# A change to a kernel

A Trainium2 kernel in raw Bass. Each change is traced through the code before it is run; then its result is given, and at the end why.

## The inputs

From the reference program:

~~~python
kernel_name = 'mk_seq_preln_d1_jaxref_r8_9fd931'
~~~

The reference program's inputs, by name, type and shape:

~~~text
L0_attn_x: float32 [16, 256, 128]
L0_attn_W_kv: float32 [128, 32]
L0_attn_g_kv: float32 [32]
L0_attn_W_kdec: float32 [32, 128]
L0_attn_W_vdec: float32 [32, 128]
L0_attn_W_q: float32 [128, 64]
L0_attn_W_qdec: float32 [64, 128]
L0_attn_W_krope: float32 [128, 512]
L0_attn_W_qrope: float32 [64, 512]
L0_attn_W_o: float32 [128, 128]
L0_ffn_phi_w: float32 [2048, 128]
L0_ffn_phi_b: float32 [2048]
L0_ffn_expert_w: float32 [64, 128, 128]
L0_ffn_expert_b: float32 [64, 128]
~~~

## The kernel

This version passes the check below. Parts that the changes do not touch are left out, as marked.

~~~python
import concourse.bass as bass
from concourse import mybir
from contextlib import ExitStack
F32 = mybir.dt.float32
F32R = mybir.dt.float32r
BF16 = mybir.dt.bfloat16
F16 = mybir.dt.float16
ALU = mybir.AluOpType
ACT = mybir.ActivationFunctionType
AX = mybir.AxisListType
BATCH, T, D = 16, 256, 128
HEADS, HD, ROPE = 16, 8, 32
QR, KVR = 64, 32
# ... lines 14 to 16 left out
NS = EXPERTS * SLOTS
HALF, HALF_E = NS // 2, EXPERTS // 2
TILES = BATCH * T // 128
# ... lines 20 to 23 left out
CHUNK = 512
STEPS = BATCH * T // CHUNK
NCH = NS // 128
def wait(eng, sem, value):
    if isinstance(value, int) and value <= 0:
        return
    eng.wait_ge(sem, value)
class Chain:
    def __init__(self, eng, sem):
        self.eng, self.sem, self.per, self.n, self.base = eng, sem, None, 0, 0
# ... lines 34 to 37 left out
    def link(self, ins, meanwhile=None):
# ... lines 39 to 45 left out
def layer_kernel(nc, x, w_qkv, w_k, w_q, w_kcv, w_qc, g_kv, w_o, phi_t, phi_b, exp_w, exp_b,
                 c_ident, c_rope, c_mask, c_ones, c_same, c_dshift, c_cshift, c_expert,
                 content_d, rope_d, max_d, out):
    with ExitStack() as stack:
        def sb(name, shape, dt=F32):
            return stack.enter_context(nc.sbuf_tensor(name, shape, dt))
        x2 = sb("x2", [128, TILES, D])
# ... lines 53 to 55 left out
        ident = sb("ident", [128, 128])
        raw = sb("raw", [128, NS])
# ... lines 58 to 66 left out
        mcT, yt, shift_c, same, mc = attention_and_dispatch(
            nc, stack, x, w_qkv, w_k, w_q, w_kcv, w_qc, g_kv, w_o, phi_t, phi_b, exp_w, exp_b,
            c_ident, c_rope, c_mask, c_same, c_dshift, c_cshift, c_expert, content_d, rope_d, x2,
            xn2, xT2h, xT2l, ident, raw, high, low, e, md, mdT, den, rden, even)
        combine(nc, x2, even, xT2h, xT2l, ident, raw, high, low, mcT, yt, shift_c, same, mc, out)
def attention_and_dispatch(nc, outer, x, w_qkv, w_k, w_q, w_kcv, w_qc, g_kv, w_o, phi_t, phi_b,
                           exp_w, exp_b, c_ident, c_rope, c_mask, c_same, c_dshift, c_cshift,
                           c_expert, content_d, rope_d, x2, xn2, xT2h, xT2l, ident, raw, high, low,
                           e, md, mdT, den_d, rden_d, even):
    with ExitStack() as stack, ExitStack() as first:
# ... lines 77 to 80 left out
        def sem(name):
            return stack.enter_context(nc.semaphore(name))
# ... lines 83 to 86 left out
        wkh, wkl, wqh, wql = high[:, 0:1024], low[:, 0:1024], high[:, 1024:], low[:, 1024:]
        gain = sb("gain", [128, 1])
        wqkv = sb("wqkv", [128, QR + KVR])
        wlh, wll = sb("wlh", [128, 2 * QR + KVR], F32R), sb("wll", [128, 2 * QR + KVR], F32R)
        wqch, wqcl = sb("wqch", [128, 128], F32R), sb("wqcl", [128, 128], F32R)
# ... lines 92 to 114 left out
        cf = sb("cf", [128, 2 * T])
        ch, cl = sb("ch", [128, 2 * T], F16), sb("cl", [128, 2 * T], F16)
        qs = [sb(f"qs{i}", [128, HEADS, T], F16) for i in range(2)]
        ks = [sb(f"ks{i}", [128, HEADS, T], F16) for i in range(2)]
# ... lines 119 to 139 left out
        thT = later("thT", [128, 2, 4, 128])
        st, mo = later("st_d", [128, 8, 6]), later("mo_d", [128, 8, 2])
        sv, power_d = later("sv_d", [128, 2, 8]), later("power_d", [128, 8])
        sr, nb_d = later("sr_d", [128, 2, 8]), later("nb_d", [128, 2, 8])
        score = pb("score", [128, 4, 512])
        sums = pb("sums", [128, 1024])
        acc, proj = sums[:, 0:512], sums[:, 512:1024]
        pre, post = pb("pre", [128, 512]), pb("post", [128, 512])
# ... lines 148 to 153 stand in the diff
        first_loaded, loaded, x_first = sem("first_loaded"), sem("weights_loaded"), sem("x_first")
# ... lines 155 to 160 stand in the diff
        c_set, weights_ready = sem("chain_setup"), sem("weights_ready")
        c_ln1, mom1, rstd1_ready, nb1_ready = (sem("chain_ln1"), sem("moments1"), sem("rstd1"),
                                               sem("nb1"))
        c_ln2, mom2, rstd2_ready, nb2_ready = (sem("chain_ln2"), sem("moments2"), sem("rstd2"),
                                               sem("nb2"))
        var_ready, var2_ready, skv_ready = sem("var_ready"), sem("var2_ready"), sem("skv_ready")
        xn_ready, xT_ps, xTh_ready, xTl_ready = (sem("xn_ready"), sem("xT_ps"), sem("xTh_ready"),
                                                 sem("xTl_ready"))
# ... lines 169 to 172 left out
        proj_done, proj_read = sem("proj_done"), sem("proj_read")
# ... lines 174 to 216 left out
            sem("x_ps"), sem("sx_ready"), sem("th_ready"), sem("th_ps"), sem("thT_ready"),
            sem("d_y_ps"), sem("d_y_ready"))
        xs = raw
        TILE_STEPS = 2 * TILES + 3
        WITH = [(LAST - 1, 2), (LAST - 1, 6), (LAST - 1, 7)] + [(LAST, s) for s in range(8)]
        def tile_at(k, s):
            return WITH.index((k, s)) if (k, s) in WITH else None
        def made(u, lag):
# ... lines 225 to 231 stand in the diff
                step(k, k % 2, {lead: 0 <= k + lead < BATCH for lead in range(-3, 4)})
        def weighed(s):
            return (-1, s + 2) if s < 6 else (0, s - 6)
        LATE = ()
        def unit_heads(u):
            for e in range(2):
                g = 2 * (u % 2) + e
                yield g, e, 8 * (u // 4) + 2 * g + (u // 2) % 2
        CONTENT = 4
        PHI_AT = [(BATCH - 2, 5), (BATCH - 2, 7), (BATCH - 1, 1), (BATCH - 1, 3)]
        def phi_chunk(k, s):
            return PHI_AT.index((k, s)) if (k, s) in PHI_AT else None
        CHUNKS = [(0, 0), (0, 1), (1, 0), (1, 1), None, (0, 2), (0, 3), (1, 2), (1, 3)]
        AT_SLOT = [(1, 5), (1, 6), (1, 7), (1, 8), (2, 0), (2, 1), (2, 2), (2, 3)]
        with nc.Block() as block:
# ... lines 247 to 258 stand in the diff
                    sp.dma_start(craw[64 * i:64 * i + 64, 0, :], w_qc).then_inc(loaded, 16)
                for half in range(2):
                    sp.dma_start(wo[64 * half:64 * half + 64, :],
                                 w_o.rearrange("(g e c) n -> e g c n", g=GROUPS, e=2)[half]
                                 ).then_inc(loaded, 16)
                sp.dma_start(x2[:, 4:10, :], x_v[:, 4:10, :]).then_inc(x_rest, 16)
                sp.dma_start(x2[:, 10:, :], x_v[:, 10:, :]).then_inc(x_rest, 16)
                def step(k, par, has):
# ... lines 267 to 270 left out
                    def send(p, half, side, buf, part, sent):
                        sp.dma_start(rope_at(p, side, part)[half].rearrange("r g n -> g r n"),
                                     buf[:, :]).then_inc(sent, 16)
                    def send_hi(b, p, half, side):
                        wait(sp, rope_hi, 4 * b + 2 * half + side + 1)
                        send(p, half, side, rh[side], 0, hi_out[side])
                    def send_lo(b, p, half, side):
                        wait(sp, rope_lo, 4 * b + 2 * half + side + 1)
                        send(p, half, side, rl[side], 1, lo_out[side])
                    def fetch(b, p, half):
                        heads = slice(8 * half, 8 * half + 8)
                        arrived = stack_in[half][p]
                        for side, dst, rows in ((0, ks[p], ((0, 64), (32,))),
                                                (1, qs[p], ((0, 32), (64,)))):
                            for part, out_done in ((0, hi_out), (1, lo_out)):
                                wait(sp, out_done[side], 16 * (2 * b + half + 1))
                                src = rope_at(p, side, part)[half]
                                for r in rows[part]:
                                    sp.dma_start(dst[r:r + 32, heads, :].rearrange(
                                                     "p h t -> p (h t)"),
                                                 src.rearrange("r g n -> r (g n)")
                                                 ).then_inc(arrived, 16)
                        wait(sp, content_out, 32 * (b + 1))
                        for side, dst, parts in ((0, ks[p], (0, 1, 0)), (1, qs[p], (0, 0, 1))):
                            for i, part in enumerate(parts):
                                src = content_d[p, part].rearrange("p n -> (p n)").rearrange(
                                        "(s e d n) -> s e d n", s=2, e=2, d=HD)[1 - side, half]
                                sp.dma_start(dst[96 + 8 * i:104 + 8 * i, heads, :].rearrange(
                                                 "p h t -> p (h t)"),
                                             src).then_inc(arrived, 16)
                    if has[1]:
                        send_lo(k + 1, nxt, 0, 0)
                        send_hi(k + 1, nxt, 0, 1)
                        wait(sp, content_lo, k + 2)
                        for part, buf in ((0, ch), (1, cl)):
                            sp.dma_start(content_d[nxt, part].rearrange("p n -> (p n)").rearrange(
# ... lines 307 to 310 left out
                        if k == -1:
                            sp.wait_ge(filled, 2)
                            sp.wait_ge(filled_late, 2)
                        wait(sp, st_done, 8 * (k - 1) + 4)
# ... lines 315 to 317 left out
                    if has[1]:
                        send_hi(k + 1, nxt, 1, 1)
                        send_lo(k + 1, nxt, 1, 1)
                        wait(sp, st_done, 8 * k)
# ... lines 322 to 324 left out
                    if k == 0:
                        sp.wait_ge(weights_ready, 1)
                        sp.dma_start(raw[:, :], phi_t).then_inc(phi_in, 16)
                        sp.dma_start(bias[:, :], phi_b.unsqueeze(0)).then_inc(phi_in, 16)
                    if k == BATCH:
                        sp.wait_ge(phi_ps, 4)
                        sp.dma_start(raw[0:ROWS, HALF:], c_dshift).then_inc(shift_in, 16)
                steps(step)
                sp.wait_ge(xT2l_ready, BATCH)
                sp.dma_start(same[:, :], c_same).then_inc(c_in, 16)
                sp.dma_start(rawc[:, :], c_cshift).then_inc(c_in, 16)
                sp.dma_start(ew[:, :, :], exp_w.rearrange("n d h -> d n h")).then_inc(ew_in, 16)
                by_place = exp_b.rearrange("(c i) h -> i c h", i=4)
                for i in range(4):
                    sp.dma_start(eb[32 * i:32 * i + 32, :, :], by_place[i].unsqueeze(0)
                                 .broadcast_to([32, NCH, D])).then_inc(eb_in, 16)
                sp.wait_ge(shift_in, 16)
            @block.gpsimd
            def _(pool):
# ... lines 344 to 349 left out
                for n, (place, value) in enumerate(fills):
                    pool.memset(place, value).then_inc(zeroed, 1)
                    pool.wait_ge(zeroed, n + 1)
# ... lines 353 to 361 left out
                def step(k, par, has):
                    def inverse_root(dst, src, ready, done, turn):
                        wait(pool, ready, turn)
                        pool.tensor_tensor(dst[:, :], src[:, :], power[:, :],
# ... lines 366 to 376 left out
                    def add(b, side, half):
                        turn = 4 * b + 2 * half + side
                        wait(pool, proj_read, 9 * b + (5 * half + 2 * side + 2))
# ... lines 380 to 383 left out
                    def rest(b, side, half):
# ... lines 385 to 387 left out
                        pool.tensor_tensor(rl[side][:, :], rot[side][:, :], rh[side][:, :],
                                           ALU.subtract).then_inc(rope_lo, 1)
                    if k == -2:
                        pool.wait_ge(cast, 3)
                        pool.memset(differ[0:1, 0:127], -1.0).then_inc(zeroed, 1)
                        pool.memset(pairs(ks[1]), MINUS_ONES).then_inc(filled_late, 1)
                        pool.memset(pairs(qs[1]), 0.0).then_inc(filled_late, 1)
                        pool.wait_ge(filled_late, 2)
                    for s in range(8):
# ... lines 397 to 411 left out
                        if s == 1 and has[1]:
                            wait(pool, content_hi, k + 2)
                            wait(pool, content_out, 32 * (k + 1))
                            pool.tensor_tensor(cl[:, :], cf[:, :], ch[:, :],
                                               ALU.subtract).then_inc(content_lo, 1)
# ... lines 417 to 432 left out
                for u in range(len(WITH), TILE_STEPS):
                    tile(u)
                for half in range(2):
                    pool.wait_ge(sv_ready, half + 1)
                    pool.tensor_tensor(sr[:, half, :], sv[:, half, :], power_d[:, :],
                                       ALU.pow).then_inc(sr_ready, 1)
            @block.scalar
# ... lines 440 to 458 stand in the diff
                    for i in range(2):
                        act.activation(mask[:, i, :], maskf[:, :], ACT.Copy).then_inc(cast, 1)
                def tile(u):
                    if u == 0:
                        act.wait_ge(shift_in, 16)
                        act.activation(shift, raw[0:ROWS, HALF:], ACT.Copy).then_inc(d_cast, 1)
                    if made(u, 1):
# ... lines 466 to 468 left out
                        act.activation(mdT[:, b, :], turn_md, ACT.Copy).then_inc(mdT_ready, 1)
# ... lines 470 to 473 left out
                        if u > TILES:
                            t = u - 1 - TILES
                            act.wait_ge(mc_ps, t + 1)
                            act.activation(mcT[:, 128 * t:128 * t + 128], turn_mc,
                                           ACT.Copy).then_inc(mcT_ready, 1)
                def step(k, par, has):
# ... lines 480 to 489 left out
                    def rotary_hi(b, side, half):
# ... lines 491 to 493 left out
                        act.activation(rh[side][:, :], rot[side][:, :],
                                       ACT.Copy).then_inc(rope_hi, 1)
                    def maxima_out(b, p, half):
# ... lines 497 to 499 left out
                        act.activation(mT[half][:, :], max_at[half][:, :],
                                       ACT.Copy).then_inc(mT_ready, 1)
                        wait(act, mT_ready, turn + 1)
                        act.dma_start(qs[p][120:121, 8 * half:8 * half + 8, :],
                                      mT[half][:, :]).then_inc(m_in, 16)
                    def normalise(dst, b, scale, shift, ready, done):
                        wait(act, ready, b + 1)
                        for i in range(2):
                            ins = act.activation(dst(i), x2[:, 2 * b + i, :], ACT.Identity,
                                                 bias=shift[:, i:i + 1], scale=scale[:, i:i + 1])
                        ins.then_inc(done, 1)
                    for s in range(8):
                        if s == 4 and has[0]:
                            maxima_out(k, par, 0)
# ... lines 514 to 520 stand in the diff
                            act.activation(accs[:, :], acc[:, :], ACT.Copy).then_inc(accs_ready, 1)
                        exps(s)
                        if s == 0 and has[-1]:
                            maxima_out(k - 1, 1 - par, 1)
                        if s == 0 and has[1]:
                            wait(act, proj_read, 9 * (k + 1) + CONTENT + 1)
                            wait(act, content_out, 32 * (k + 1))
                            act.activation(ch[:, :], cf[:, :], ACT.Copy).then_inc(content_hi, 1)
                        if s == slot(k, 0) and has[-2]:
                            wait(act, oT_ps, k - 1)
                            wait(act, y_ps, k - 2)
                            act.activation(outT[:, :], post[:, 0:T],
                                           ACT.Copy).then_inc(outT_ready, 1)
                        if s == 0 and has[1]:
                            rotary_hi(k + 1, 1, 0)
                        if s == 1 and has[2]:
# ... lines 537 to 539 left out
                            act.activation(xTh[:, :], pre[:, 0:T], ACT.Copy).then_inc(xTh_ready, 1)
                        if k == -2 and s == 1:
                            prepare()
                        if s == 3 and has[1]:
                            rotary_hi(k + 1, 0, 1)
                        if s == 3 and has[2]:
                            wait(act, lat_ps, k + 3)
                            wait(act, proj_done, 9 * (k + 1))
                            act.activation(lq[par][:, :], pre[:, T:2 * T],
                                           ACT.Copy).then_inc(qh_ready, 1)
# ... lines 550 to 557 left out
                        if s == 5 and has[2]:
# ... lines 559 to 561 left out
                            for i in range(2):
                                ins = act.activation(
                                    kvn[:, i], lat[:, KVR * i:KVR * i + KVR].unsqueeze(1)
                                    .broadcast_to([128, 4, KVR]), ACT.Copy,
# ... lines 566 to 569 left out
                        if s == 6 and has[2]:
                            wait(act, kvT_ps, k + 3)
                            wait(act, v_ps, k + 1)
                            act.activation(lkv[par][:, :], pre[:, 0:T],
                                           ACT.Copy).then_inc(kvh_ready, 1)
                        if s == slot(k, 6) and has[-2]:
                            wait(act, xT2_ps, k - 1)
                            act.activation(xT2h[:, T * (k - 2):T * (k - 1)], post[:, 0:T],
                                           ACT.Copy).then_inc(xT2h_ready, 1)
                        if s == 7 and has[1]:
                            wait(act, v_ps, k + 2)
                            wait(act, pv_done, 4 * k)
                            for c in range(2):
                                ins = act.activation(
                                    vp[1 - par][:, :, c, :, 16 * c:16 * c + 8],
                                    pre[:, T:].rearrange("p (i c h d) -> p i c h d", i=2, c=2,
                                                         h=8)[:, :, c], ACT.Copy)
                            ins.then_inc(v_ready, 1)
                        if s == 7 and has[2]:
                            rotary_hi(k + 2, 0, 0)
                        j = phi_chunk(k, s)
                        if j is not None:
                            act.wait_ge(phi_ps, j + 1)
                            act.activation(high[:, 512 * j:512 * j + 512], proj[:, :],
                                           ACT.Copy).then_inc(high_ready, 1)
# ... lines 595 to 600 stand in the diff
                steps(step)
                for u in range(len(WITH), TILE_STEPS):
                    tile(u)
                act.wait_ge(c_in, 32)
                act.activation(shift_c[:, :], rawc[:, :], ACT.Copy).then_inc(shift_cast, 1)
                def tanh(g):
                    half = g // 2
                    act.wait_ge(sx_ready, half + 1)
# ... lines 609 to 615 left out
                def turned(g):
                    act.wait_ge(th_ps, g + 1)
                    wait(act, d_y_ps, g - 1)
                    act.activation(thT[:, g % 2].rearrange("p i t -> p (i t)"),
                                   turned_bank(g), ACT.Copy).then_inc(thT_ready, 1)
# ... lines 621 to 631 left out
                    exp0(c)
                tanh(2)
                exp0(4)
                tanh(3)
                turned(2)
                exp0(5)
                turned(3)
                for c in range(6, NCH):
# ... lines 640 to 648 stand in the diff
                                                             e=2, c=2)
                        dst = cgain[:, part, :].rearrange(
                            "p (e d g c) -> p e d g c" if part == 0 else "p (c e g d) -> p c e g d",
                            e=2, g=GROUPS, c=2)
                        for c in range(2):
                            at = (slice(None),) * 4 + (c,) if part == 0 else (slice(None), c)
                            ins = dve.tensor_scalar(dst[at], src[at], gain[:, 0:1],
                                                    float(KVR) ** 0.5, ALU.mult, ALU.mult)
                    setup.link(ins)
                    setup.link(dve.tensor_copy(wkcv[:, :, :], cgain[:, :, :]))
# ... lines 659 to 673 stand in the diff
                        if made(u, 2):
                            dve.wait_ge(den_sum, u - 1)
                            wait(dve, scaled, u - 3)
                            dve.reciprocal(rden_d[:, u % 2, :], den_d[:, :]).then_inc(e_sums, 1)
                    if made(u, 0):
                        lg = logits_of(u)
                        dve.wait_ge(lg_done, u + 1)
                        wait(dve, md_ps, u)
# ... lines 682 to 731 left out
                def step(k, par, has):
# ... lines 733 to 744 left out
                                              mx[:, half, 2, :], ALU.max).then_inc(mx_ready, 1)
                    def rotate(s):
                        lead, m = AT_SLOT[s]
                        if not has[lead]:
                            return
                        b, (side, c) = k + lead, CHUNKS[m]
                        wait(dve, proj_done, 9 * b + m + 1)
# ... lines 752 to 758 stand in the diff
                            ins = dve.bn_stats(stats[:, i, :], x2[:, 2 * b + i, :])
                        ins.then_inc(chain, 1)
                    def moments_of(b, stats, chain, moments, passed, var, done):
                        wait(dve, chain, b + 1)
                        for i in range(2):
                            ins = dve.bn_aggr(moments[:, i, :], stats[:, i, :])
                        ins.then_inc(passed, 1)
# ... lines 766 to 772 left out
                    for s in range(8):
# ... lines 774 to 786 left out
                        if s == 0 and has[0]:
                            maxima(s)
                        if s == 3 and has[-2]:
                            moments_of(k - 2, stats2, c_ln2, moments2, mom2, var2, var2_ready)
                        rotate(s)
                        if s == 1 and has[2]:
                            wait(dve, xTh_ready, k + 3)
# ... lines 794 to 801 stand in the diff
                            dve.tensor_tensor(x2[:, at, :], post[:, T:].rearrange(
                                                  "p (i d) -> p i d", i=2), x2[:, at, :],
                                              ALU.add).then_inc(x2_ready, 1)
                            wait(dve, x2_ready, k - 1)
                            stats_of(k - 2, stats2, c_ln2)
                        if s == 3 and has[2]:
                            wait(dve, qh_ready, k + 3)
                            wait(dve, ssum_ready, k + 3)
                            dve.tensor_tensor(lq[par][64:128, :], pre[64:128, T:2 * T],
                                              lq[par][64:128, :].bitcast(F32),
# ... lines 812 to 817 stand in the diff
                            if k + 3 < 2:
                                dve.wait_ge(x_first, 16)
                            else:
                                dve.wait_ge(x_rest, 32)
                            stats_of(k + 3, stats, c_ln1)
                            moments_of(k + 3, stats, c_ln1, moments, mom1, var, var_ready)
                        if s == 6 and has[2]:
                            wait(dve, kvh_ready, k + 3)
                            dve.tensor_tensor(lkv[par][64:128, :], pre[64:128, 0:T],
                                              lkv[par][64:128, :].bitcast(F32),
                                              ALU.subtract).then_inc(kvl_ready, 1)
                        if s == slot(k, 6) and has[-2]:
                            wait(dve, xT2h_ready, k - 1)
                            at = slice(T * (k - 2), T * (k - 1))
                            dve.tensor_tensor(xT2l[:, at], post[:, 0:T], xT2h[:, at].bitcast(F32),
                                              ALU.subtract).then_inc(xT2l_ready, 1)
                        if s == 7 and has[3]:
                            shift_of(nb, moments, rstd, rstd1_ready, k + 4, nb1_ready)
                        j = phi_chunk(k, s)
                        if j is not None:
                            dve.wait_ge(high_ready, j + 1)
                            at = slice(512 * j, 512 * j + 512)
                            dve.tensor_tensor(low[:, at], proj[:, :], high[:, at].bitcast(F32),
                                              ALU.subtract).then_inc(low_ready, 1)
                        u = tile_at(k, s)
# ... lines 843 to 854 stand in the diff
                slot_moments(1)
                dve.wait_ge(eb_in, 64)
                def by_slot(g):
                    dve.wait_ge(d_y_ps, g + 1)
                    dve.tensor_tensor(yt[:, 4 * g:4 * g + 4, :],
                                      sums[:, 512 * (g % 2):512 * (g % 2) + 512].rearrange(
                                          "p (i h) -> p i h", i=4), eb[:, 4 * g:4 * g + 4, :],
                                      ALU.add).then_inc(d_y_ready, 1)
                def add0(c):
                    dve.wait_ge(exp0_done, c + 1)
                    wait(dve, added0, c - 1)
                    first = even[0][:, 0, :] if c == 1 else raw[:, 0:512]
                    dve.tensor_tensor(raw[:, 0:512], first, even[c // 4][:, c % 4, :],
# ... lines 868 to 878 left out
            def _(pe):
                def slots(half):
                    pe.wait_ge(xs_ready, half + 1)
                    pe.wait_ge(e_done, 2 * TILES - 1 + half)
                    for i in range(8):
                        c = 8 * half + i
                        ins = pe.transpose(logits_of(half)[:, 128 * i:128 * i + 128],
                                           xs[:, 128 * c:128 * c + 128], ident[:, :])
                    ins.then_inc(x_ps, 1)
                def tile(u):
                    t, rnd = u % TILES, u // TILES
                    if made(u, 1):
# ... lines 891 to 895 left out
                        pe.transpose(turn_md, md[:, :], ident[:, :]).then_inc(md_ps, 1)
# ... lines 897 to 939 left out
                        ins.then_inc(summed, 1)
                    if u > TILES and made(u, 1):
                        v = u - 1 - TILES
                        pe.wait_ge(mcm_ready, v + 1)
                        wait(pe, mcT_ready, v)
                        if v == 0:
                            pe.wait_ge(xT2l_ready, BATCH)
# ... lines 947 to 953 stand in the diff
                            wait(pe, ql_ready, b + 1)
                        q = lq[p][:, :]
                        if m == CONTENT:
                            wait(pe, kvl_ready, b + 1)
                            parts = (((wqch[:, :], q), (wqcl[:, :], q)),
                                     ((wkcv[:, 0, :], lkv[p][:, :]),))
                        else:
                            side, c = CHUNKS[m]
                            parts = []
                            for a in range(2):
                                w = slice(256 * c + 128 * a, 256 * c + 128 * a + 128)
                                if side == 0:
                                    parts.append(((wkh[:, w], xTh[:, :]), (wkh[:, w], xTl[:, :]),
                                                  (wkl[:, w], xTh[:, :])))
                                else:
# ... lines 969 to 975 stand in the diff
                        lead, u = weighed(s)
                        if not has[lead]:
                            return
                        b, p = k + lead, (par + lead) % 2
                        wait(pe, exp_done, 8 * b + u)
                        if u % 4 == 0:
                            wait(pe, m_in, 16 * (2 * b + u // 4 + 1))
                        for g, e, h in unit_heads(u):
                            for i, j in ((0, 0), (0, 1), (1, 1)):
                                at = 128 * PLACES[e][i, j]
                                ins = pe.matmul(score[:, e, at:at + 128],
                                                ks[p][:, h, 128 * i:128 * i + 128],
                                                qs[p][:, h, 128 * j:128 * j + 128],
                                                start=True, stop=True)
                        ins.then_inc(st_done, 1)
                    def queries_by_keys(s):
# ... lines 992 to 994 left out
                        for g, e, h in unit_heads(s):
# ... lines 996 to 999 left out
                            for i, j, at in ((0, 0, 0), (1, 1, 128), (1, 0, 256)):
                                ins = pe.matmul(bank[:, at:at + 128],
                                                qs[par][0:120, h, 128 * i:128 * i + 128],
                                                ks[par][0:120, h, 128 * j:128 * j + 128],
                                                start=False, stop=True, skip_group_check=True)
                        ins.then_inc(rows_done, 1)
                    def weigh(quarter):
                        half, c = quarter // 2, quarter % 2
                        wait(pe, masked, 8 * (k - 1) + 2 * quarter + 2)
                        for i, q in ((0, 0), (0, 1), (1, 1)):
                            for g in range(GROUPS):
                                at = 128 * PLACES[g % 2][i, q]
                                to = T * half + 128 * q
                                ins = pe.matmul(acc[32 * g:32 * g + 32, to:to + 128],
# ... lines 1014 to 1027 left out
                            ins = pe.transpose(max_at[half][:, 128 * i:128 * i + 128],
                                               mx[:, half, i, :], ident16[:, :])
                        ins.then_inc(mT_ps, 1)
                    def turn_two(dst, src, done):
                        for i in range(2):
                            ins = pe.transpose(dst[:, 128 * i:128 * i + 128], src(i), ident[:, :])
                        ins.then_inc(done, 1)
                    def next_chunk(s):
# ... lines 1036 to 1043 stand in the diff
                        if u is not None:
                            tile(u)
                        if has[0]:
                            queries_by_keys(s)
                        if s == 0 and has[-1]:
                            turn_maxima(k - 1, 1)
# ... lines 1050 to 1055 stand in the diff
                        if s == 1 and has[2]:
                            wait(pe, xn_ready, k + 3)
                            wait(pe, kvl_ready, k + 2)
                            wait(pe, v_ready, k + 1)
                            wait(pe, mT_ready, 2 * k)
                            turn_two(pre[:, 0:T], lambda i: xn[:, i, :], xT_ps)
                        if s == 6 and has[2]:
                            wait(pe, kvn_ready, k + 3)
# ... lines 1064 to 1091 left out
                        if s == 2 and has[2]:
                            wait(pe, xTl_ready, k + 3)
                            wait(pe, v_ready, k + 1)
                            if k == -2:
                                pe.wait_ge(latents_ready, 1)
                            passes = ((wlh, xTh), (wlh, xTl), (wll, xTh))
                            for n, (w, moving) in enumerate(passes):
                                ins = pe.matmul(pre[:, T:2 * T], w[:, 0:2 * QR], moving[:, :],
                                                start=(n == 0), stop=(n == 2))
                            wait(pe, kvn_ready, k + 2)
                            for i in range(2):
                                for n, (w, rows) in enumerate(passes):
                                    ins = pe.matmul(lat[:, KVR * i:KVR * i + KVR],
                                                    rows[:, 128 * i:128 * i + 128],
                                                    w[:, 2 * QR:], start=(n == 0), stop=(n == 2))
# ... lines 1107 to 1116 left out
                        if s == 7 and has[-1]:
# ... lines 1118 to 1121 left out
                            for i in range(2):
                                for half in range(2):
                                    at = T * half + 128 * i
                                    to = T * i + 128 * half
                                    ins = pe.transpose(post[:, to:to + 128], accs[:, at:at + 128],
                                                       ident[:, :])
                            ins.then_inc(o_ps, 1)
                        j = phi_chunk(k, s)
                        if j is not None:
                            pe.wait_ge(phi_in, 32)
                            pe.wait_ge(proj_read, 9 * BATCH)
                            wait(pe, low_ready, j)
                            at = slice(512 * j, 512 * j + 512)
                            pe.matmul(proj[:, :], differ[:, :], raw[:, at], start=True, stop=False)
                            pe.matmul(proj[:, :], last[:, :], bias[:, at], start=False,
# ... lines 1137 to 1142 left out
                def turn(g):
                    pe.wait_ge(th_ready, g + 1)
                    wait(pe, thT_ready, g - 1)
                    for i in range(4):
                        ins = pe.transpose(turned_bank(g)[:, 128 * i:128 * i + 128],
                                           th[:, 4 * g + i, :], ident[:, :])
# ... lines 1149 to 1197 left out
def combine(nc, x2, even, xT2h, xT2l, ident, raw, phT_h, phT_l, mcT, yt, shift, same, mc, out):
    with ExitStack() as stack:
# ... lines 1200 to 1203 left out
        def sem(name):
            return stack.enter_context(nc.semaphore(name))
        odd = sb("ec", [128, NCH, CHUNK])
        e = [even, [odd[:, 4 * j:4 * j + 4, :] for j in range(4)]]
        esum, rden, yT = (raw[:, CHUNK * i:CHUNK * i + CHUNK] for i in range(3))
        acc = sb("acc_c", [128, 4, CHUNK])
        FROM, TO = 8, 14
        hi, lo = (sb(f"ec_{n}", [128, TO - FROM, CHUNK], F32R) for n in ("hi", "lo"))
# ... lines 1212 to 1239 left out
        with nc.Block() as block:
            @block.sync
            def _(sp):
                def step(q, par, make, use, end):
                    if end:
                        sp.wait_ge(res_ready, q - 1)
                        sp.dma_start(out_v[:, 4 * (q - 2):4 * (q - 1), :],
                                     res[:, par]).then_inc(stored[par], 16)
                steps(step)
                for i in range(2):
                    sp.wait_ge(stored[i], 16 * STEPS // 2)
            @block.scalar
            def _(act):
                def step(q, par, make, use, end):
                    if end:
                        act.wait_ge(y_ps, q - 1)
                        wait(act, t_ps, q - 2)
                        act.activation(yT[:, :], yps[:, :], ACT.Copy).then_inc(yT_ready, 1)
                    def rounded(j):
                        act.wait_ge(scaled, 4 * (q - 1) + place(q, j))
                        act.activation(hi[:, place_of(j), :], e[1 - par][j][:, divided(j), :],
                                       ACT.Copy).then_inc(hi_ready, 1)
# ... lines 1262 to 1270 left out
                act.activation(yt_h[:, :, :], yt[:, FROM:TO, :], ACT.Copy).then_inc(yth_ready, 1)
                steps(step)
            @block.vector
            def _(dve):
                def step(q, par, make, use, end):
                    def gather(j):
# ... lines 1277 to 1280 left out
                        else:
                            dve.wait_ge(added, 4 * (q - 1) + j - 1)
                            first = acc[:, :, :]
                        dve.tensor_tensor(acc[:, :, :], first, e[par][j],
                                          ALU.add).then_inc(added, 1)
                    def fold():
                        dve.wait_ge(added, 4 * (q - 1) + 3)
                        dve.tensor_tensor(acc[:, 0:2, :], acc[:, 0:2, :], acc[:, 2:4, :],
# ... lines 1289 to 1291 left out
                        dve.tensor_tensor(esum[:, :], acc[:, 0, :], acc[:, 1, :],
# ... lines 1293 to 1298 left out
                    def rest(j):
                        dve.wait_ge(hi_ready, 2 * (q - 1) + j - 1)
                        dve.tensor_tensor(lo[:, place_of(j), :], e[1 - par][j][:, divided(j), :],
                                          hi[:, place_of(j), :].bitcast(F32),
                                          ALU.subtract).then_inc(rest_ready, 1)
# ... lines 1304 to 1315 left out
                    if end:
                        dve.wait_ge(t_ps, q - 1)
                        wait(dve, stored[par], 16 * (q // 2 - 1))
                        dve.tensor_tensor(res[:, par], tps[:, :]
                                          .rearrange("p (i d) -> p i d", i=4),
                                          x2[:, 4 * (q - 2):4 * (q - 1), :],
# ... lines 1322 to 1340 left out
                dve.tensor_tensor(yt_l[:, :, :], yt[:, FROM:TO, :], yt_h[:, :, :].bitcast(F32),
                                  ALU.subtract).then_inc(ytl_ready, 1)
                steps(step)
            @block.tensor
            def _(pe):
                def step(q, par, make, use, end):
# ... lines 1347 to 1363 left out
                    def weigh(j):
                        first, two = 4 * j, 4 * j
                        if split(q) and j >= 2:
# ... lines 1367 to 1370 left out
                            for c in range(first, two):
                                d = c - FROM
                                pe.matmul(yps[:, :], yt_h[:, d, :], hi[:, d, :],
                                          start=False, stop=False)
                                pe.matmul(yps[:, :], yt_h[:, d, :], lo[:, d, :],
                                          start=False, stop=False)
                                ins = pe.matmul(yps[:, :], yt_l[:, d, :], hi[:, d, :],
# ... lines 1378 to 1395 left out
                    if end:
# ... lines 1397 to 1399 left out
                        for i in range(4):
                            ins = pe.transpose(tps[:, 128 * i:128 * i + 128],
                                               yT[:, 128 * i:128 * i + 128], ident[:, :])
# ... lines 1403 to 1413 left out
def kernel(**inputs):
# ... lines 1415 to 1438 left out
    arrays = {
        "x": a["L0_attn_x"],
        "w_qkv": np.concatenate([a["L0_attn_W_q"], a["L0_attn_W_kv"]], axis=1),
        "w_k": rotary_columns(a["L0_attn_W_krope"]),
        "w_q": rotary_columns(a["L0_attn_W_qrope"]),
        "w_kcv": np.stack([a["L0_attn_W_kdec"], a["L0_attn_W_vdec"]], axis=1),
        "w_qc": a["L0_attn_W_qdec"],
        "g_kv": a["L0_attn_g_kv"].reshape(KVR, 1),
# ... lines 1447 to 1451 left out
        "c_ident": np.eye(128, dtype=np.float32),
# ... lines 1453 to 1459 left out
    content_d = nc.dram_tensor("content_d", (2, 2, 128, 2 * T), F16, kind="Internal").ap()
# ... lines 1461 to 1466 left out
~~~

## The check

Each version is built for the chip and then run in the instruction-level simulator with its race detector on. The run must end, and the outputs must be finite and agree with the reference within bounds. A version can fail by a data race, a semaphore race, a deadlock, NaN or inf, wrong values, a read of memory that it has not written, or a refusal by the build. The simulator fills memory that was never written with NaN and refuses most reads of bytes that still belong to an earlier tile.

## Change 1, to the kernel above

~~~diff
--- before.py
+++ after.py
@@ -148,6 +148,9 @@
         content_raw = craw[:, 0, :].rearrange("p (g e c d) -> p e d g c", g=GROUPS, e=2, c=2)
         def content_order(tile):
             return tile[:, :].rearrange("p (e d g c) -> p e d g c", e=2, d=HD, g=GROUPS)
+        AHEAD = 13
+        def proj_of(n):
+            return acc if n < AHEAD and n % 2 else proj
         lat = pre[:, 0:2 * KVR]
         max_at = [post[0:8, 0:128].bitcast(F16), pre[0:8, 0:128].bitcast(F16)]
         latents_cast, latents_ready = sem("latents_cast"), sem("latents_ready")
@@ -155,6 +158,8 @@
         x_rest, few_loaded = sem("x_rest"), sem("few_loaded")
         zeroed, filled, cast = sem("zeroed"), sem("stacks_filled"), sem("weights_cast")
         filled_late = sem("late_stacks_filled")
+        wk_in, wk_cast, wk_ready = sem("wk_in"), sem("wk_cast"), sem("wk_ready")
+        wq_in, wq_cast, wq_ready = sem("wq_in"), sem("wq_cast"), sem("wq_ready")
         MINUS_ONES = -0.007857322692871094
         def pairs(stack):
             return stack[96:128, :, :].rearrange("p h t -> p (h t)").bitcast(F32)
@@ -225,7 +230,7 @@
             return 0 <= u - lag < 2 * TILES
         def slot(k, s):
             return s + 1 if (k, s) >= WITH[1] else s
-        LOADS = 9
+        LOADS = 6
         STACKED = 16 * 12
         def steps(step):
             for k in range(FIRST, LAST + 1):
@@ -247,12 +252,12 @@
             @block.sync
             def _(sp):
                 x_v = x.rearrange("b (i p) d -> p (b i) d", p=128)
-                for dst, src in ((ident[:, :], c_ident), (wqkv[:, :], w_qkv)):
+                sp.dma_start(x2[:, 0:4, :], x_v[:, 0:4, :]).then_inc(x_first, 16)
+                for dst, src in ((wqkv[:, :], w_qkv), (ident[:, :], c_ident)):
                     sp.dma_start(dst, src).then_inc(first_loaded, 16)
-                sp.dma_start(x2[:, 0:4, :], x_v[:, 0:4, :]).then_inc(x_first, 16)
-                sp.dma_start(raw[:, 0:1024], w_k).then_inc(loaded, 16)
+                sp.dma_start(raw[:, 0:1024], w_k).then_inc(wk_in, 16)
                 for i in range(2):
-                    sp.dma_start(raw[64 * i:64 * i + 64, 1024:], w_q).then_inc(loaded, 16)
+                    sp.dma_start(raw[64 * i:64 * i + 64, 1024:], w_q).then_inc(wq_in, 16)
                 for dst, src in ((rope[:, :, :], c_rope), (maskf[:, :], c_mask)):
                     sp.dma_start(dst, src).then_inc(loaded, 16)
                 for i in range(2):
@@ -440,19 +445,19 @@
             def _(act):
                 for i in range(4):
                     act.dma_start(craw[32 * i:32 * i + 32, 1:3, :], w_kcv).then_inc(few_loaded, 16)
+                for i in range(4):
+                    act.dma_start(gain[32 * i:32 * i + 32, :], g_kv).then_inc(few_loaded, 16)
                 act.wait_ge(first_loaded, 32)
                 act.activation(wlh[:, 0:QR], wqkv[:, 0:QR], ACT.Copy)
                 act.activation(wlh[:, QR:], wqkv[:, :], ACT.Copy).then_inc(latents_cast, 1)
-                for i in range(4):
-                    act.dma_start(gain[32 * i:32 * i + 32, :], g_kv).then_inc(few_loaded, 16)
                 def prepare():
+                    act.wait_ge(wq_in, 32)
+                    act.activation(wqh, raw[:, 1024:], ACT.Copy).then_inc(wq_cast, 1)
                     act.activation(ident16[:, :], ident[:, :], ACT.Copy).then_inc(cast, 1)
                     act.activation(identb[:, :], ident[:, :], ACT.Copy).then_inc(cast, 1)
                     act.wait_ge(zeroed, 6)
                     act.activation(differ[:, 0:127], ident[:, 1:128], ACT.Copy).then_inc(cast, 1)
                     act.wait_ge(loaded, 16 * LOADS)
-                    act.activation(wkh, raw[:, 0:1024], ACT.Copy).then_inc(cast, 1)
-                    act.activation(wqh, raw[:, 1024:], ACT.Copy).then_inc(cast, 1)
                     for c in range(2):
                         act.activation(content_order(wqch)[:, :, :, :, c],
                                        content_raw[:, :, :, :, c], ACT.Copy).then_inc(cast, 1)
@@ -514,7 +519,8 @@
                         if s == 0 and has[1]:
                             wait(act, proj_done, 9 * (k + 1) + CONTENT + 1)
                             wait(act, content_lo, k + 1)
-                            act.activation(cf[:, :], proj[:, :], ACT.Copy).then_inc(proj_read, 1)
+                            act.activation(cf[:, :], proj_of(9 * (k + 1) + CONTENT),
+                                           ACT.Copy).then_inc(proj_read, 1)
                         if s == 7 and has[-1]:
                             wait(act, pv_done, 4 * k)
                             wait(act, o_ps, k - 1)
@@ -595,6 +601,9 @@
                         if s == 7 and has[3]:
                             wait(act, xT_ps, k + 3)
                             normalise(lambda i: xn[:, i, :], k + 3, rstd, nb, nb1_ready, xn_ready)
+                        if s == 7 and k == -3:
+                            act.wait_ge(wk_in, 16)
+                            act.activation(wkh, raw[:, 0:1024], ACT.Copy).then_inc(wk_cast, 1)
                         u = tile_at(k, s)
                         if u is not None:
                             tile(u)
@@ -640,9 +649,8 @@
                     exp0(c)
             @block.vector
             def _(dve):
-                def prepare():
+                def keys_content():
                     setup = Chain(dve, c_set)
-                    dve.wait_ge(loaded, 16 * LOADS)
                     dve.wait_ge(few_loaded, 16 * 8)
                     for part, order in ((0, "p e d g c"), (1, "p c e g d")):
                         src = craw[:, 1 + part, :].rearrange("p (g e c d) -> " + order, g=GROUPS,
@@ -659,15 +667,30 @@
                     for r in (32, 96):
                         dve.tensor_tensor(wkcv[r:r + 32, :, :], cgain[r:r + 32, :, :],
                                           wkcv[r:r + 32, :, :].bitcast(F32), ALU.subtract)
-                    dve.wait_ge(cast, 9)
+                def rotary_weights():
+                    dve.wait_ge(wk_cast, 1)
+                    dve.tensor_tensor(wkl, raw[:, 0:1024], wkh.bitcast(F32),
+                                      ALU.subtract).then_inc(wk_ready, 1)
+                    dve.wait_ge(wq_cast, 1)
+                    dve.tensor_tensor(wql, raw[:, 1024:], wqh.bitcast(F32),
+                                      ALU.subtract).then_inc(wq_ready, 1)
+                def queries_content():
+                    dve.wait_ge(loaded, 16 * LOADS)
+                    dve.wait_ge(cast, 7)
                     for c in range(2):
-                        dve.tensor_tensor(content_order(wqcl)[:, :, :, :, c],
-                                          content_raw[:, :, :, :, c],
-                                          content_order(wqch)[:, :, :, :, c].bitcast(F32),
-                                          ALU.subtract)
-                    for lo, whole, hi in ((wkl, raw[:, 0:1024], wkh), (wql, raw[:, 1024:], wqh)):
-                        ins = dve.tensor_tensor(lo, whole, hi.bitcast(F32), ALU.subtract)
+                        ins = dve.tensor_tensor(content_order(wqcl)[:, :, :, :, c],
+                                                content_raw[:, :, :, :, c],
+                                                content_order(wqch)[:, :, :, :, c].bitcast(F32),
+                                                ALU.subtract)
                     ins.then_inc(weights_ready, 1)
+                    dve.wait_ge(weights_ready, 1)
+                dve.memset(pairs(ks[0]), MINUS_ONES).then_inc(filled, 1)
+                dve.memset(pairs(qs[0]), 0.0).then_inc(filled, 1)
+                dve.wait_ge(latents_cast, 1)
+                dve.tensor_tensor(wll[:, 0:QR], wqkv[:, 0:QR], wlh[:, 0:QR].bitcast(F32),
+                                  ALU.subtract)
+                dve.tensor_tensor(wll[:, QR:], wqkv[:, :], wlh[:, QR:].bitcast(F32),
+                                  ALU.subtract).then_inc(latents_ready, 1)
                 def tile(u):
                     t, rnd = u % TILES, u // TILES
                     def reciprocal():
@@ -752,7 +775,7 @@
                         if c % 2 == 0:
                             wait(dve, rope_sum, 4 * b + 2 * (c // 2) + side - 1)
                         dve.tensor_tensor(prod[side][:, c % 2],
-                                          proj[:, :].rearrange("p (a t) -> p a t", a=2),
+                                          proj_of(9 * b + m).rearrange("p (a t) -> p a t", a=2),
                                           rope[:, :, :], ALU.mult).then_inc(proj_read, 1)
                     def stats_of(b, stats, chain):
                         for i in range(2):
@@ -794,8 +817,7 @@
                             dve.tensor_tensor(xTl[:, :], pre[:, 0:T], xTh[:, :].bitcast(F32),
                                               ALU.subtract).then_inc(xTl_ready, 1)
                         if k == -2 and s == 1:
-                            dve.memset(pairs(qs[0]), 0.0).then_inc(filled, 1)
-                            prepare()
+                            rotary_weights()
                         if s == 2 and has[-2]:
                             wait(dve, y_ps, k - 1)
                             at = slice(2 * (k - 2), 2 * (k - 1))
@@ -812,6 +834,8 @@
                                               ALU.subtract).then_inc(ql_ready, 1)
                             dve.tensor_scalar(skv[:, :], ssum[:, :], float(KVR * RMS_EPS), None,
                                               ALU.add).then_inc(skv_ready, 1)
+                        if s == 3 and k == -2:
+                            queries_content()
                         if s == slot(k, 3) and has[-2]:
                             shift_of(nb2, moments2, rstd2, rstd2_ready, k - 1, nb2_ready)
                         if s == 5 and has[3]:
@@ -843,12 +867,7 @@
                         if u is not None:
                             tile(u)
                     if k == -3:
-                        dve.memset(pairs(ks[0]), MINUS_ONES).then_inc(filled, 1)
-                    dve.wait_ge(latents_cast, 1)
-                    dve.tensor_tensor(wll[:, 0:QR], wqkv[:, 0:QR], wlh[:, 0:QR].bitcast(F32),
-                                      ALU.subtract)
-                    dve.tensor_tensor(wll[:, QR:], wqkv[:, :], wlh[:, QR:].bitcast(F32),
-                                      ALU.subtract).then_inc(latents_ready, 1)
+                        keys_content()
                 steps(step)
                 for u in range(len(WITH), TILE_STEPS):
                     tile(u)
@@ -947,7 +966,9 @@
                         pe.transpose(turn_mc, mcm[:, v % 2, :], ident[:, :]).then_inc(mc_ps, 1)
                 def step(k, par, has):
                     def project(b, p, m):
-                        wait(pe, proj_read, 9 * b + m)
+                        n = 9 * b + m
+                        ahead = n < AHEAD and n not in (CONTENT, CONTENT + 1)
+                        wait(pe, proj_read, n - 1 if ahead else n)
                         if m == 0:
                             wait(pe, xTl_ready, b + 1)
                         if m == 2:
@@ -969,7 +990,7 @@
                                     parts.append(((wqh[:, w], q), (wql[:, w], q)))
                         for a, passes in enumerate(parts):
                             for i, (w, moving) in enumerate(passes):
-                                ins = pe.matmul(proj[:, T * a:T * a + T], w, moving,
+                                ins = pe.matmul(proj_of(n)[:, T * a:T * a + T], w, moving,
                                                 start=(i == 0), stop=(i == len(passes) - 1))
                         ins.then_inc(proj_done, 1)
                     def keys_by_queries(s):
@@ -1036,8 +1057,9 @@
                         lead, m = AT_SLOT[s]
                         if has[lead]:
                             if (k, s) == (-2, 4):
-                                pe.wait_ge(zeroed, 14)
-                                pe.wait_ge(weights_ready, 1)
+                                pe.wait_ge(wk_ready, 1)
+                            if (k, s) == (-2, 6):
+                                pe.wait_ge(wq_ready, 1)
                             project(k + lead, (par + lead) % 2, m)
                     for s in range(8):
                         u = tile_at(k, s)
@@ -1050,6 +1072,9 @@
                         if s == 4 and has[0]:
                             turn_maxima(k, 0)
                         if s == 0 and has[1]:
+                            if k == -1:
+                                pe.wait_ge(zeroed, 14)
+                                pe.wait_ge(weights_ready, 1)
                             project(k + 1, 1 - par, CONTENT)
                         if s not in LATE:
                             keys_by_queries(s)
~~~

### Trace

1. Hunks in order.
 - New `AHEAD = 13` and `proj_of(n)`: odd n below 13 goes to `acc` (`sums[:, 0:512]`, one bank), everything else to `proj` (`sums[:, 512:1024]`, the next bank).
 - Six new semaphores: `wk_in/wk_cast/wk_ready` and `wq_in/wq_cast/wq_ready`.
 - `LOADS` 9 to 6.
 - sync: x2 tiles 0:4 go first, ident and wqkv swap, w_k and w_q get their own semaphores.
 - scalar: gain DMAs go earlier, the wqh cast goes to the top of `prepare`, the wkh cast to (k=-3, s=7), and `cf` is read through `proj_of`.
 - vector: `prepare` splits into `keys_content`, `rotary_weights` and `queries_content`; both `filled` memsets and `wll` go before the steps; `rotate` reads `proj_of`.
 - tensor: `project` waits `n - 1` when ahead and writes `proj_of(n)`; the `zeroed`/`weights_ready` waits move from (-2,4) to k=-1, s=0; `wk_ready` and `wq_ready` waits are added.

2. Counts. `loaded` now receives rope and maskf (2), craw halves (2) and wo (2): 6 DMAs, and `16 * LOADS` is 96. This agrees. `wk_in` has one DMA and is waited at 16; `wq_in` has two and is waited at 32. `few_loaded` has 4 w_kcv plus 4 gain DMAs, 128, as waited. `cast` now has ident16, identb, differ, two wqch and two mask: 7, matching `dve.wait_ge(cast, 7)`. The pool's `wait_ge(cast, 3)` still means ident16, identb, differ, because the wqh cast counts on `wq_cast`.

3. Which n run where? `AT_SLOT` gives n=0..3 at k=-2, s=4..7. At k=-1 come content n=4 at s=0, n=5..8 at s=0..3, and n=9..12 at s=4..7. n=13 is content at k=0. Banks: 0 proj, 1 acc, 2 proj, 3 acc, 4 proj, 5 acc, ..., 11 acc, 12 proj, 13 proj.

4. Is any bank overwritten before its reader is done?
 - n=1 waits 0 and is the first use of acc.
 - n=2 waits 1, so read 0 of proj is done. n=3 waits 2, so read 1 is done.
 - n=4 and n=5 wait 4 and 5 in full.
 - n=6 waits 5, which covers read 4 (proj). n=7 waits 6, which covers read 5 (acc).
 - n=9 waits 8, read 7 done. n=12 waits 11, read 10 done.
 - n=13 is not ahead and waits 13, so read 12 of the same bank is done.
 Up to n=12 each write needs only read n-2, and count n-1 gives exactly reads 0..n-2. Writer and reader that overlap in time are in different banks, so no collision arises.

5. `proj_read` has two incrementers: DVE in `rotate` and ACT for content. Could DVE's read 5 stand in for ACT's read 4? Matmul n=5 is issued only at `proj_read >= 5`, because `CONTENT + 1` is excluded from ahead. So read 5 cannot exist before read 4 is counted. In the other direction, n=4 waits for all four DVE reads. At n=13, PE waits 13 before ACT can see `proj_done` 14, and n=14 waits 14. The pool waits in `add` (2, 4, 7, 9 plus 9b) therefore see an ordered count. The two exclusions close the semaphore-race question.

6. Other users of acc. `weigh` waits `masked >= 8*(k-1)+2*quarter+2`, which is work on batch k-1, first at k=1. PE passed n=13 with `proj_read >= 13` at k=0, after DVE's read of n=11. ACT's `accs` copy comes later still. `bank` in `queries_by_keys` is in left-out lines 996 to 999; `score` has four banks, of which `keys_by_queries` takes only two. Nothing printed puts it on acc.

7. Operands of the early projects. m=0 and m=1 read wkh, wkl, xTh, xTl. At (-2,4), `pe.wait_ge(wk_ready, 1)`: the increment is on the wkl subtract, after `wait_ge(wk_cast, 1)`, itself after ACT's `wait_ge(wk_in, 16)`. The chain covers DMA, high and low. m=2 at s=6 reads wqh and wql; `wq_ready` sits behind `wq_cast` and `wq_in` 32. All 128 partitions of raw columns 1024 and up are loaded by the two halves.

8. `rotate` reads `rope`, which arrives on `loaded`. `rotary_weights` does not wait `loaded`, so is rope covered at (-2,4)? `queries_content()` at k=-2, s=3 does `dve.wait_ge(loaded, 16 * LOADS)`. `rotate(0..3)` at k=-2 returns early, as lead 1 gives batch -1. The first read is at s=4, behind the wait.

9. `zeroed` 14 and `weights_ready` now come only at k=-1, s=0. What does PE do in between? At k=-2 only the has[2] blocks run: transposes of xn, latents, the kvn transpose, projects 0..3. Their printed operands are written in full by ACT, DVE or DMA; kvn is written by broadcast over four copies. `wqch`, `wqcl` and `wkcv` are first needed by content n=4, which stands just after the moved waits. The value matmul is in left-out lines; `wait(act, v_ps, k + 2)` under has[1] puts its first batch at k=-1. `wo`, masks and `vp` serve later steps.

10. `weights_ready` also guards the `phi_t` DMA into raw at k=0. Its increment is on the last subtract of `queries_content`, behind wkl and wql in DVE's strict FIFO, and ACT's casts were awaited by DVE. `craw` and `wkcv` work in `keys_content` precedes it too, so its unsignalled last writes to wkcv are covered in the same way.

11. Same-engine reads after writes on DVE. `keys_content` keeps its `setup.link` waits before `wkcv` is read back. `rotary_weights` reads raw and high, neither written by DVE. The two `wll` writes are disjoint, 0:QR and QR onward, and read `wlh` after `latents_cast`. `gain` is read after `few_loaded` 128. `wll` is complete before `latents_ready`, which PE awaits at k=-2, s=2.

12. Early memsets of `pairs(ks[0])` and `pairs(qs[0])`: rows 96 to 127. Earlier they followed DVE waits that reached the pool; now nothing orders them against the pool's `fills`, whose list is left out. The printed pool memsets on stacks touch only ks[1] and qs[1], and `zeroed` is a separate semaphore from `filled`. SP waits `filled` 2 and `filled_late` 2 before fetching. No printed overlap.

13. Deadlock check. ACT at (-3,7) waits only the w_k DMA. At (-2,1) ACT copies xTh first, then `prepare` waits wq_in, `zeroed` 6 and `loaded`. DVE at (-2,1) takes xTl, then wk_cast and wq_cast, both earlier on ACT than anything needing DVE. `cast` 7 at s=3 follows `qh_ready`, which ACT issues after `prepare`. PE's s=2 latents wait `xTl_ready` and `latents_ready`, both earlier on DVE. The pool's `cast` 3 needs only ACT. No cycle appears.

14. Legality: the six semaphores add to a count that cannot be totalled, against the 256 on the core, of which some are reserved. No SBUF or PSUM allocation grows, and each `proj_of` target is one 2 KiB bank. ACT and DVE may read either.

15. Weighing: every printed chain closes. The riskiest new access is PE writing one bank while the previous chunk is still unread. It is closed by `wait(pe, proj_read, n - 1 if ahead else n)` with exclusions at 4 and 5 and the switch at 13. Left over are the hidden fills and the hidden value matmul. The forecast is that this version should pass.

Verdict before the run: it passes the check (chance of passing: 87 in 100).

### Result

The version passed the check.

## Why change 1 passed

A near version failed with a semaphore race:

~~~text
SemaphoreRace: DVE (I-3901) increments semaphore 144:proj_read from 5 to 6 and is not ordered after Activation (I-1958)'s wait for it >= 5, which can be met by Activation (I-1956) (incremented it to 5) and also by this update: on hardware the wait may pass after either.
~~~

From that version to this one:

~~~diff
--- before.py
+++ after.py
@@ -968,5 +968,6 @@
                     def project(b, p, m):
                         n = 9 * b + m
-                        wait(pe, proj_read, n - 1 if n < AHEAD else n)
+                        ahead = n < AHEAD and n not in (CONTENT, CONTENT + 1)
+                        wait(pe, proj_read, n - 1 if ahead else n)
                         if m == 0:
                             wait(pe, xTl_ready, b + 1)
~~~

`proj_read` is one semaphore raised by two engines: ACT after copying content chunk n=4 into `cf`, DVE after each rotary chunk. ACT then waits `9 * (k + 1) + CONTENT + 1`, which is 5 at k=-1, before it reads `cf`.

With two banks PE may run one chunk ahead. The place most easily broken is n=5. Had it waited only 4, PE could fill `acc` and raise `proj_done` while ACT's read 4 was outstanding. DVE's increment could then bring the count to 5 before ACT's own.

The near version used `n - 1 if n < AHEAD else n`. Its message says so: DVE (I-3901) raises `proj_read` from 5 to 6 and could also meet Activation (I-1958)'s wait for 5, meant for I-1956.

The line `ahead = n < AHEAD and n not in (CONTENT, CONTENT + 1)` makes n=5 wait 5, so DVE's read 5 can follow only ACT's. It also makes n=4 wait 4, so ACT's increment cannot stand in for DVE's fourth, which the pool awaits at 4. The n=4 case alone was not run.

Banks stay safe because count n-1 proves read n-2. The rule, that an increment must not be able to meet a wait meant for another, comes from the message; the numbers come from the code.

On a chip. No chip run of this version is shown, and a pass in the simulator leaves that open.

The trace in hindsight. The forecast was right. Step 5 decided it: it names both incrementers and closes n=5 and n=4 by the exclusions; the near version's reported race is the one at n=5. Step 4's bank recount holds.

Step 13 is false in "ACT at (-3,7) waits only the w_k DMA" and "both earlier on ACT than anything needing DVE". `normalise` stands just before the `wkh` cast and waits `nb1_ready`, which DVE raises. No cycle follows, since `shift_of` at (-3,7) precedes `rotary_weights` on DVE. "The pool's `cast` 3 needs only ACT" is false too: the third `cast` stands behind `act.wait_ge(zeroed, 6)`, and the pool raises `zeroed`; its `fills` loop stands before its wait for `cast` 3, and the run did not deadlock.

Steps 6, 9 and 12 rested partly on left-out lines (`bank`, the value matmul, `fills`), and step 14 on an untotalled semaphore count; the pass settles these for the checker only.

To carry over. When a second PSUM bank lets a producer run ahead of its readers, and two engines raise the same read-count semaphore, recheck every wait on that count where the incrementing engine changes, as well as the reuse of each bank.
